# A change to a kernel

A Trainium2 kernel in raw Bass. Each change is traced through the code before it is run; then its result is given, and at the end why.

## The inputs

From the reference program:

~~~python
kernel_name = 'mk_early_fusion_embed_d1_tok_img768_r4_2223f8'
~~~

The reference program's inputs, by name, type and shape:

~~~text
x: float32 [32, 3, 84, 84]
x_txt: int32 [32, 128]
L0_tok_conv_w: float32 [192, 3, 16, 16]
L0_tok_conv_b: float32 [192]
L0_tok_pos_table: float32 [1024, 192]
L0_txt_turns: float32 [50257, 8]
L0_txt_poly_coeffs: float32 [8, 5, 192]
L0_txt_pos_table: float32 [512, 192]
L0_txt_ln_gamma: float32 [192]
L0_txt_ln_beta: float32 [192]
L0_attn_qkv_w: float32 [576, 192]
L0_attn_qkv_b: float32 [576]
L0_attn_proj_w: float32 [192, 192]
L0_attn_proj_b: float32 [192]
L0_ffn_Wg: float32 [3, 192]
L0_ffn_W1: float32 [3, 192, 768]
L0_ffn_b1: float32 [3, 768]
L0_ffn_W2: float32 [3, 768, 192]
L0_ffn_b2: float32 [3, 192]
~~~

## The kernel

This version passes the check below. Parts that the changes do not touch are left out, as marked.

~~~python
from contextlib import ExitStack
import numpy as np
import concourse.bass as bass
from concourse import mybir
ALU = mybir.AluOpType
ACT = mybir.ActivationFunctionType
F32 = mybir.dt.float32
BF16 = mybir.dt.bfloat16
F16 = mybir.dt.float16
I16 = mybir.dt.int16
U8, U16 = mybir.dt.uint8, mybir.dt.uint16
I32 = mybir.dt.int32
AX = mybir.AxisListType.X
RMAX = bass.bass_isa.ReduceOp.max
P = 128
B, NI, NT = 32, 25, 128
N = NI + NT
T = B * N
# ... lines 19 to 22 left out
G = B // 4
NTILE = B + G
H, HD = 12, 16
HT = H // 4
RT = H + HT
E, FF = 3, 768
KI = 6
FT = FF // P
# ... lines 31 to 46 left out
class Ctx:
    def __init__(self, nc, stack, dram):
        self.nc, self.stack, self.d = nc, stack, dram
        self.step_done, self.steps_done = self.sem("step_done"), 0
        self.passed = self.sem("passed")
    def sb(self, name, shape, dt=F32, stack=None):
        return (stack or self.stack).enter_context(self.nc.sbuf_tensor(name, shape, dt))
    def ps(self, name, shape, dt=F32, stack=None):
        return (stack or self.stack).enter_context(self.nc.psum_tensor(name, shape, dt))
    def sem(self, name):
        return self.stack.enter_context(self.nc.semaphore(name))
def embed(k, m):
    nc, d = k.nc, k.d
    Hres, xnT, ident = m["H"], m["xnT"], m["ident"]
# ... lines 61 to 63 left out
    with ExitStack() as st:
        sb = lambda n, s, t=F32: k.sb(n, s, t, st)
# ... lines 66 to 75 left out
        pimg, pfeat = k.ps("pimg", [P, 512], F32, st), k.ps("pfeat", [P, 512], F32, st)
        pemb = k.ps("pemb", [P, HALVES, 512], F32, st)
        ptext, pimage = k.ps("ptext", [P, 2, 512], F32, st), k.ps("pimage", [P, 512], F32, st)
        in_ids, in_ident, in_emb, in_wimg, in_conv = (k.sem(x) for x in ("in_ids", "in_ident", "in_emb", "in_wimg", "in_conv"))
        in_w, wmax_ok, lns = k.sem("in_w"), k.sem("wmax_ok"), k.sem("lns")
        m["lns"] = lns
        in_patch = [k.sem(f"in_patch{i}") for i in range(PIECES)]
        gathered = [k.sem(f"gathered{i}") for i in range(4)]
        img_acc, img_out = k.sem("img_acc"), k.sem("img_out")
        feat_set, feat_sq, feat_ok, featT_ps, featT_sb, emb_acc = (k.sem(x) for x in ("feat_set", "feat_sq", "feat_ok", "featT_ps", "featT_sb", "emb_acc"))
        stats1, aggr1, var1_ok, rstd1_ok, scaled_ok, h_ok = (
            k.sem(x) for x in ("stats1", "aggr1", "var1_ok", "rstd1_ok", "scaled_ok", "h_ok"))
        stats2, aggr2, var2_ok, rstd2_ok, shift_ok, xn_ok, xt_ps, xt_out = (
            k.sem(x) for x in ("stats2", "aggr2", "var2_ok", "rstd2_ok", "shift_ok", "xn_ok", "xt_ps", "xt_out"))
        m["norm_sems"] = stats2, aggr2, var2_ok, rstd2_ok, shift_ok, xn_ok, xt_ps
# ... lines 91 to 94 left out
        with nc.Block() as block:
            @block.sync
            def _(sp):
                sp.dma_start(ids[:, :], d["ids"]).then_inc(in_ids, 16)
                sp.dma_start(ident[:, :], d["ident"]).then_inc(in_ident, 16)
# ... lines 100 to 143 left out
            def _(pe):
                pe.wait_ge(in_ident, 16)
                pe.wait_ge(in_emb, 64)
                def embedding(g):
# ... lines 148 to 150 left out
                    for h in range(2):
                        mm = pe.transpose(pfeat[:, h * P:(h + 1) * P], feat[:, 4 * g + 2 * h:4 * g + 2 * h + 2, :].rearrange("p b f -> p (b f)"), ident[:, :])
# ... lines 153 to 163 left out
                    for half in range(2):
# ... lines 165 to 169 left out
                        pe.matmul(pair, ident[:, :], postxt[:, :], start=False, stop=True).then_inc(emb_acc, 1)
                def turn(g):
                    pe.wait_ge(xn_ok, g + 1)
                    if g > 0:
                        pe.wait_ge(xt_out, g)
                    for kt in range(2):
                        for w in range(4):
                            pe.transpose(ptext[0:CK[kt], kt, w * P:(w + 1) * P], xn[:, g % 2, w, kt * P:kt * P + CK[kt]], ident[:, :])
                        mm = pe.transpose(pimage[0:CK[kt], kt * P:(kt + 1) * P], xn[:, g % 2, 4, kt * P:kt * P + CK[kt]], ident[:, :])
                    mm.then_inc(xt_ps, 1)
                embedding(0)
                for g in range(G):
                    if g + 1 < G:
                        embedding(g + 1)
                    if g > 0:
                        turn(g - 1)
                turn(G - 1)
            @block.scalar
            def _(act):
# ... lines 189 to 193 left out
                def normalize(g):
                    act.wait_ge(shift_ok, g + 1)
                    if g >= 2:
                        act.wait_ge(xt_ps, g - 1)
# ... lines 198 to 201 left out
                def collect(g):
                    act.wait_ge(xt_ps, g + 1)
# ... lines 204 to 223 left out
            def _(v):
# ... lines 225 to 231 left out
                v.memset(m["ones"][:, :], 1.0)
                v.memset(ep[:, :, :, :], -BIG)
                v.wait_ge(in_ident, 16)
                v.tensor_copy(m["identb"][:, :], ident[:, :])
# ... lines 236 to 256 left out
                def statistics2(g):
                    v.wait_ge(h_ok, 4 * g + 4)
# ... lines 259 to 264 left out
                def affine(g):
# ... lines 266 to 268 left out
                    for w in range(4):
                        v.wait_ge(scaled_ok, 4 * g + w + 1)
                        v.scalar_tensor_tensor(Hres[:, 4 * g + w, :], Hres[:, 4 * g + w, :], rstd1[:, g, w:w + 1], beta[:, :], ALU.mult, ALU.add).then_inc(h_ok, 1)
# ... lines 272 to 308 left out
def wait_apart(eng, sem, value, passed):
    eng.wait_ge(sem, value)
    eng.sem_inc(passed, 1)
def chained(k, eng):
    def link(ins):
        k.steps_done += 1
        ins.then_inc(k.step_done, 1)
        eng.wait_ge(k.step_done, k.steps_done)
# ... lines 317 to 324 left out
def quant_inputs(k, m):
    nc, d = k.nc, k.d
    xnT, ident, xqT, wqT, wdT = m["xnT"], m["ident"], m["xqT"], m["wqT"], m["wdT"]
    wp, ones, csrow, ep = m["wp"], m["ones"], m["csrow"], m["ends"]
    with ExitStack() as st:
        sb = lambda n, s, t=F32: k.sb(n, s, t, st)
# ... lines 331 to 338 left out
        pcs, pw = k.ps("pcs", [P, 512], F32, st), k.ps("pw", [P, 3, 1024], BF16, st)
        lns = m["lns"]
        gmax_ok, csd, csps, xr, xred, wready, wps, x_ok = (
            k.sem(x) for x in ("gmax_ok", "csd", "csps", "xr", "xred", "wready", "wps", "x_ok"))
        m["extremes"] = xr, xred
        packed = xnT[:, 1, 0:T // 2]
        with nc.Block() as block:
# ... lines 346 to 369 left out
            def _(pe):
                pe.wait_ge(csd, 1)
                for kt in range(2):
                    mm = pe.matmul(pcs[:, kt * P:kt * P + CK[kt]], ones[:, :], diag[:, kt, 0:CK[kt]], start=True, stop=True)
# ... lines 374 to 383 left out
            def _(v):
# ... lines 385 to 397 left out
                for kt in range(2):
                    ins = v.tensor_scalar(diag[:, kt, :], ident[:, :], cs[:, kt:kt + 1], None, ALU.mult)
# ... lines 400 to 420 left out
                for half, rows in enumerate((low, high)):
# ... lines 422 to 426 left out
def range_h(k, m):
    nc = k.nc
    xqT, wqT, wdT = m["xqT"], m["wqT"], m["wdT"]
    TILES, NCH, W, SLOTS, LAG = 5, 6, T // 12, 4, 2
    UNITS = NCH * TILES
    with ExitStack() as st:
        sb = lambda n, s, t=F32: k.sb(n, s, t, st)
# ... lines 434 to 436 left out
        ph = k.ps("ph", [P, SLOTS, 2, 512], F32, st)
        prod, seen, parted, split, gap_ok = (k.sem(x) for x in ("h_prod", "h_seen", "h_parted", "h_split", "h_gap_ok"))
# ... lines 439 to 441 left out
        with nc.Block() as block:
            @block.tensor
            def _(pe):
                for s in range(SLOTS):
                    pe.matmul(ph[:, s, 0, 0:W], wdT[:, 0, 0:P], xqT[:, 0, 0:W], start=True, stop=True)
                def differences(n):
# ... lines 448 to 452 left out
                    if n >= SLOTS:
                        pe.wait_ge(seen, n - SLOTS + 2)
                    for kt in range(2):
                        mm = pe.matmul(ph[:, n % SLOTS, 1, 0:W], wdT[:, kt, t * P:(t + 1) * P], gap[:, kt, i * W:(i + 1) * W],
                                       start=(kt == 0), stop=(kt == 1), skip_group_check=True)
                    mm.then_inc(parted, 1)
                def extremes(n):
                    i, t = divmod(n, TILES)
                    pe.wait_ge(split, n + 1)
                    low, high = (ph[:, n % SLOTS, e, 0:W] for e in range(2))
# ... lines 463 to 481 left out
            def _(act):
                act.activation(minus[:, :, :], wdT[:, :, :], ACT.Copy, scale=-1.0)
                for n in range(UNITS):
                    act.wait_ge(parted, n + 1)
                    act.activation(ph[:, n % SLOTS, :, 0:W], ph[:, n % SLOTS, 1, 0:W].unsqueeze(1).to_broadcast([P, 2, W]), ACT.Relu).then_inc(split, 1)
            @block.vector
            def _(v):
# ... lines 489 to 496 left out
                for n in range(UNITS):
                    i, t = divmod(n, TILES)
                    v.wait_ge(prod, n + 1)
                    v.tensor_reduce(ends[:, :, t, i], ph[:, n % SLOTS, :, 0:W], AX, ALU.max).then_inc(seen, 1)
# ... lines 501 to 511 left out
def quant_qkv(k, m):
    nc, d = k.nc, k.d
    xqT, xqI, wqT, qk, vt, vi = (m[x] for x in ("xqT", "xqI", "wqT", "qk", "vt", "vi"))
    NCH, W = B // 2, 2 * N
    with ExitStack() as st:
        sb = lambda n, s, t=F32: k.sb(n, s, t, st)
        qi = sb("qi", [P, 2, 3, W], I16)
        ones, diag, rows, ident = sb("ones_v", [P, P]), sb("diag_v", [P, 2, 3, P]), sb("rows_v", [P, 2, C]), m["ident"]
        vf, v16, unit = sb("vf", [P, 2, 2, C]), sb("v16", [P, 2, 2, C], I16), sb("v_unit", [P, 1])
        unit_twice = sb("v_unit_twice", [P, 1])
        pq, pv = k.ps("pq", [P, 2, 3, 512], F32, st), k.ps("pv", [P, 2, 512], F32, st)
        q_prod, q_int, q_done, diag_ok, row_ps, v_prod, v_scaled, v_int, v_done, vrows, unit_set = (
            k.sem(x) for x in ("q_prod", "q_int", "q_done", "diag_ok", "row_ps", "v_prod", "v_scaled", "v_int", "v_done", "vrows", "unit_set"))
# ... lines 525 to 530 left out
        with nc.Block() as block:
            @block.tensor
            def _(pe):
# ... lines 534 to 548 left out
                for j in range(2):
                    for t in range(3):
                        mm = pe.matmul(pv[:, j, t * P:(t + 1) * P], ones[:, :], diag[:, j, t, :], start=True, stop=True)
                mm.then_inc(row_ps, 1)
                def body(i, z):
# ... lines 554 to 556 left out
                    if not (isinstance(i, int) and i == NCH - 1):
# ... lines 558 to 577 left out
            def _(v):
# ... lines 579 to 583 left out
                link(v.memset(ones[:, :], 1.0))
                for j, col in enumerate((m["ap"], m["biasp"])):
                    for t in range(3):
                        ins = v.tensor_scalar(diag[:, j, t, :], ident[:, :], col[:, 6 + t:7 + t], None, ALU.mult)
# ... lines 588 to 623 left out
class Stage:
    def __init__(self, k, m, name):
        self.m = m
        self.kb, self.qb = m["kb"], m["qb"]
        self.loaded = [k.sem(f"{name}_loaded{i}") for i in range(2)]
        self.scored = k.sem(name + "_scored")
    def free(self, eng, n, u):
        if not (isinstance(n, int) and n < 2):
            eng.wait_ge(self.scored, (n - 1) * (RT // 3))
    def load(self, sp, n, u):
        self.free(sp, n, u)
        for j in range(4):
            r = slice(32 * j, 32 * j + 32)
            sp.dma_start(self.kb[r, u, :, j, :], self.m["qk"][r, n, HT:2 * HT, :]).then_inc(self.loaded[u], 16)
            sp.dma_start(self.qb[r, u, :, j, :], self.m["qk"][r, n, 0:HT, IW:N]).then_inc(self.loaded[u], 16)
    def ready(self, pe, n, half, u):
        pe.wait_ge(self.loaded[u], (half + 1) * 128)
    def scores_at(self, pe, n, u, i, bank, top=None, pick=None):
# ... lines 642 to 650 left out
def range_scores(k, m):
    W, RING, SLOTS = N // 2 + 1, 4, 4
    with ExitStack() as st:
        sb = lambda n, s, t=F32: k.sb(n, s, t, st)
        kbflat, qb = sb("rs_kb", [P, RING * HT * 4 * N], BF16), sb("rs_qb", [P, RING, HT, 4, 32], BF16)
        kb = kbflat[:, :].rearrange("p (u t j n) -> p u t j n", u=RING, t=HT, j=4)
        nq, nqb = sb("rs_minus_q", [P, RING, HT, NT], BF16), sb("rs_minus_qb", [P, RING, HT, 4, 32], BF16)
        zero, ends = sb("rs_zero", [P, 5 * W], BF16), sb("rs_ends", [P, 2, B, RT])
        con, ident, pick, qk = m["con"], m["ident"], m["pick"], m["qk"]
        mm1, mm2, own = sb("sm1", [P, 2]), sb("sm2", [P, 2]), sb("pick_own", [P, RT])
        banks = k.ps("rs_banks", [P, SLOTS, 2, 512], F32, st)
        cleared, placed, negated, parted, split, summed, seen, turned = (
            k.sem("rs_" + x) for x in ("cleared", "placed", "negated", "parted", "split", "summed", "seen", "turned"))
        sr, sred = m["extremes"]
        kb_in = [k.sem(f"rs_kb_in{u}") for u in range(RING)]
        vbd, own_ok = m["vbd"], k.sem("pick_own_ok")
        CLEARED = 4
        def rows(eng, body, last=0):
            for u in range(RING):
                body(u, u)
            with eng.Fori(1, B // RING - last) as i:
                for u in range(RING):
                    body(i * RING + u, u)
            for u in range(RING * last):
                body(B - RING + u, u)
        def early(n, count):
            return isinstance(n, int) and n < count
        slot = lambda u, b: (3 * u + b) % SLOTS
        columns = lambda bank: bank[:, 0:5 * W]
        with k.nc.Block() as block:
            @block.gpsimd
            def _(pool):
# ... lines 683 to 686 left out
                def place(n, u):
                    if not early(n, RING):
                        pool.wait_ge(summed, (n - RING) * 3 + 3)
# ... lines 690 to 694 left out
                    wait_apart(pool, placed, n * 4 + 4, k.passed)
# ... lines 696 to 701 left out
            def _(sp):
                sp.wait_ge(cleared, CLEARED)
                def load(n, u):
                    if not early(n, RING):
                        sp.wait_ge(summed, (n - RING) * 3 + 3)
# ... lines 707 to 714 left out
            def _(act):
                def negate(n, u):
                    if not early(n, RING):
                        act.wait_ge(summed, (n - RING) * 3 + 3)
                    act.activation(nq[:, u, :, :], qk[:, n, 0:HT, 0:NT], ACT.Copy, scale=-1.0).then_inc(negated, 1)
                def body(n, u):
                    if not (isinstance(n, int) and n + 1 == B):
                        negate(n + 1, (u + 1) % RING)
# ... lines 723 to 740 left out
            def _(pe):
                pe.wait_ge(cleared, CLEARED)
                for s in range(SLOTS):
# ... lines 744 to 748 left out
                def parts(bank):
                    return bank[:, 0:4 * W].rearrange("p (j n) -> p j n", n=W), bank[:, 4 * W:5 * W]
                def differences(n, u, b):
                    if b == 0:
                        pe.wait_ge(kb_in[u], (n - u) * 16 + 64)
                        pe.wait_ge(placed, n * 4 + 4)
                        pe.wait_ge(negated, n + 1)
                        pe.wait_ge(turned, n + 1)
                    if not (isinstance(n, int) and 3 * n + b < SLOTS):
                        pe.wait_ge(seen, n * 3 + b + 1 - SLOTS)
                    for i, (out, (q, minus, keys)) in enumerate(zip(parts(banks[:, slot(u, b), 1, :]), operands(n, u, b))):
# ... lines 760 to 762 left out
                def extremes(n, u, b):
                    pe.wait_ge(split, n * 3 + b + 1)
                    low, high = (parts(banks[:, slot(u, b), i, :]) for i in range(2))
# ... lines 766 to 768 left out
                    mm.then_inc(summed, 1)
                def body(n, u):
                    for b in range(3):
# ... lines 772 to 774 left out
                        elif not early(n, 1):
                            extremes(n - 1, (u - 1) % RING, b + 1)
                rows(pe, body)
                for b in (1, 2):
                    extremes(B - 1, (B - 1) % RING, b)
            @block.vector
            def _(v):
# ... lines 782 to 785 left out
                v.tensor_tensor(own[:, :], ident[:, 0:RT], ident[:, RT:2 * RT], ALU.add).then_inc(own_ok, 1)
                v.wait_ge(own_ok, 2)
                v.tensor_tensor(own[:, :], own[:, :], ident[:, 2 * RT:3 * RT], ALU.add).then_inc(own_ok, 1)
                v.memset(vbd[:, :, :, :, :], 0.0).then_inc(own_ok, 1)
                def body(n, u):
                    for b in range(3):
                        v.wait_ge(summed, n * 3 + b + 1)
# ... lines 793 to 827 left out
def attention(k, m):
# ... lines 829 to 833 left out
    with ExitStack() as st:
        sb = lambda n, s, t=F32: k.sb(n, s, t, st)
# ... lines 836 to 854 left out
        banks, rem = k.ps("at_banks", [P, 3, 512], F32, st), k.ps("at_rem", [P, 2, 512], F32, st)
        pT, po = k.ps("at_pT", [P, 2, 1024], BF16, st), k.ps("at_out", [P, 512], F32, st)
        sem = lambda *names: (k.sem("at_" + y) for y in names)
        set_up, top_first, topT_ps, topT_sb = sem("set_up", "top_first", "topT_ps", "topT_sb")
        words_set, evicted, oct_done, pw_done, rem_done, sq_done = sem("words_set", "evicted", "oct_done", "pw_done", "rem_done", "sq_done")
        e_done, tot_done, inv_done, w_done, y_done, i_done = sem("e_done", "tot_done", "inv_done", "w_done", "y_done", "i_done")
        pi_done, pj_index, pk_done, pj_done, tr_done, ev_done, pv_done, out_done = sem(
            "pi_done", "pj_index", "pk_done", "pj_done", "tr_done", "ev_done", "pv_done", "out_done")
        pj_loaded = k.sem("pj_loaded")
        vs_in, top_in = ([k.sem(f"at_{x}{u}") for u in range(2)] for x in ("vs_in", "top_in"))
        halves = (slice(0, HALF), slice(HALF, RT))
        flat = lambda a, r: a[:, r, :].rearrange("p w n -> p (w n)")
        bank = lambda a, b: a[:, 3 * b:3 * b + 3, :].rearrange("p w n -> p (w n)")
# ... lines 868 to 875 left out
        def batch(i, kk, lag):
            if isinstance(i, int) and not 0 <= i * 2 + kk - lag < B:
                return None
            return i * 2 + kk - lag, (kk - lag) % 2, i + (kk - lag) // 2
        def first(n, count):
            return isinstance(n, int) and n < count
        def chunks_at(i, kk):
            if not isinstance(i, int) or i > 0:
# ... lines 884 to 888 left out
        with k.nc.Block() as block:
# ... lines 890 to 921 left out
            def _(pe):
# ... lines 923 to 949 left out
                def turn(n, u, which):
                    for g in which:
                        pe.wait_ge(i_done, n * 2 + min(g, 1) + 1)
                        if g == GROUPS - 1:
                            pe.wait_ge(pi_done, n + 1)
                        slot = (u + g) % 2
                        if first(n, 1) and g < 2:
                            pe.wait_ge(topT_sb, 3 + slot)
                        else:
                            pe.wait_ge(ev_done, n * GROUPS + g - 1)
                        for j in range(6):
                            t = 6 * g + j
                            src = high[:, t, 0:NT] if t < RT else pi[:, 4 * (t - RT):4 * (t - RT) + 4, :].rearrange("p j n -> p (j n)")
                            mm = pe.transpose(pT[:, slot, j * P:(j + 1) * P], src, identb[:, :])
                        mm.then_inc(tr_done, 1)
# ... lines 965 to 982 left out
                def body(i, kk):
# ... lines 984 to 989 left out
                    if last is not None:
                        turn(last[0], last[1], (0, 1))
                    if nxt is not None:
                        scores(*nxt, (0,))
                    if last is not None:
                        turn(last[0], last[1], (2,))
# ... lines 996 to 1006 left out
            def _(act):
# ... lines 1008 to 1049 left out
                def body(i, kk):
# ... lines 1051 to 1060 left out
                    for h, which in enumerate(((0, 1), (2, 3, 4))):
# ... lines 1062 to 1073 left out
            def _(v):
# ... lines 1075 to 1092 left out
                def body(i, kk):
# ... lines 1094 to 1119 left out
                    if yb is not None:
# ... lines 1121 to 1123 left out
                        for h, half in enumerate(halves):
# ... lines 1125 to 1137 left out
                    if yb is not None:
                        for h, half in enumerate(halves):
                            wait_apart(v, y_done, nb * 2 + h + 1, k.passed)
                            v.tensor_tensor(flat(top, half).bitcast(I32), flat(top, half).bitcast(I32), flat(line, half).bitcast(I32), ALU.add).then_inc(i_done, 1)
                steps(v, body)
                raw, w16, wb, ws, wi, diag = (m["pj_" + x] for x in ("raw", "w16", "wb", "ws", "wi", "diag"))
                link(v.memset(m["pj_ones"][:, :], 1.0))
                v.wait_ge(pj_loaded, 32)
                link(v.tensor_reduce(ws[:, :], raw[:, :, :], AX, ALU.max, apply_absolute_value=True))
                link(v.tensor_scalar(ws[:, :], ws[:, :], 1e-8, 1.0 / 127.0, ALU.max, ALU.mult))
                link(v.reciprocal(wi[:, :], ws[:, :]))
                for q in range(2):
                    link(v.tensor_scalar(diag[:, q, :], m["ident"][:, :], ws[:, q:q + 1], None, ALU.mult))
# ... lines 1151 to 1155 left out
                link(v.tensor_reduce(m["pj_top"][:, :], m["qkflat"].bitcast(F32)[:, 0:seen * HT * N], AX, ALU.max))
def out_f32(m):
    return m["qkflat"].bitcast(F32)[:, 0:B // 2 * HT * N].rearrange("p (b n) -> p b n", n=HT * N)
def project(k, m):
    ident, identb, qh, qo, qp, wb, diag, brow, ones, top_out, w1h, w1l, w2h, w2l = (
        m[x] for x in ("ident", "identb", "qh", "qo", "qp", "pj_wb", "pj_diag", "pj_brow", "pj_ones", "pj_top", "w1h", "w1l", "w2h", "w2l"))
    PAIRS, CHUNKS, SLOTS = B // 2, 4, 4
    UNITS = PAIRS + G // 2
    WT = 4
    with ExitStack() as st:
        sb = lambda n, s, t=F32: k.sb(n, s, t, st)
# ... lines 1167 to 1170 left out
        mm = [sb(f"pj_mm{i}", [P, 2]) for i in range(4)]
        inv, tops, both_ends = sb("pj_inv", [P, 1]), sb("pj_tops", [P, UNITS]), sb("pj_both_ends", [2, 2])
        size = PAIRS * HT * N
        spare = lambda i: m["qkflat"][:, (2 + i) * size:(3 + i) * size]
# ... lines 1175 to 1177 left out
        w1, w2 = sb("pj_w1", [P, 2, E, FF]), sb("pj_w2", [P, E, FT, C])
        pw, pr, py = k.ps("pj_pw", [P, 1024], BF16, st), k.ps("pj_pr", [P, 512], F32, st), k.ps("pj_py", [P, SLOTS, 512], F32, st)
        wps, wdone, rps, red, redd, b_set, o_int, oq, y_acc, y_out, w_in, w_hi = (
            k.sem("pj_" + x) for x in ("wps", "wdone", "rps", "red", "redd", "b_set", "o_int", "oq", "y_acc", "y_out", "w_in", "w_hi"))
        real = out_f32(m)
        chunk = lambda a, c: a[:, c * PAIRS // CHUNKS:(c + 1) * PAIRS // CHUNKS, :, :].rearrange("p b t n -> p (b t n)")
        with k.nc.Block() as block:
            @block.sync
            def _(sp):
                sp.dma_start(w1[:, :, :, :], k.d["w1"]).then_inc(w_in, 16)
                sp.wait_ge(w_in, 16)
                sp.dma_start(w2[:, :, :, :], k.d["w2"]).then_inc(w_in, 16)
            @block.gpsimd
            def _(pool):
# ... lines 1192 to 1197 left out
                for i in range(2):
                    for e in range(E):
                        pool.tensor_tensor(w1l[:, i, e, :], w1[:, i, e, :], w1h[:, i, e, :], ALU.subtract)
                for e in range(E):
# ... lines 1202 to 1205 left out
            def _(pe):
# ... lines 1207 to 1210 left out
                for q in range(2):
                    x = pe.matmul(pr[:, q * P:q * P + CK[q]], ones[:, :], diag[:, q, 0:CK[q]], start=True, stop=True)
# ... lines 1213 to 1215 left out
                def biased(unit):
                    if unit >= SLOTS:
                        pe.wait_ge(y_out, unit - SLOTS + 1)
                    pe.matmul(py[:, unit % SLOTS, 0:2 * C], onesb[:, :], brows[:, :, :].rearrange("p w c -> p (w c)"), start=True, stop=False, skip_group_check=True)
# ... lines 1220 to 1223 left out
                for unit in range(PAIRS):
# ... lines 1225 to 1227 left out
                    for w in range(2):
                        x = row_product(py[:, unit % SLOTS, w * C:(w + 1) * C], 2 * unit + w, slice(0, NT), w == 1)
                    x.then_inc(y_acc, 1)
                for unit in range(PAIRS, UNITS):
                    biased(unit)
                    for w in range(2):
                        for j in range(4):
                            b = 8 * (unit - PAIRS) + 4 * w + j
                            x = row_product(py[32 * j:32 * j + 32, unit % SLOTS, w * C:(w + 1) * C], b, slice(IW, N), w == 1)
                    x.then_inc(y_acc, 1)
                pe.wait_ge(red, 2)
                pe.transpose(pr[0:2, 2 * P:3 * P], mm[2][:, :], ident[:, :]).then_inc(redd, 1)
                pe.wait_ge(red, 3)
                pe.matmul(pr[:, 3 * P:3 * P + 2], ones[0:2, :], both_ends[:, :], start=True, stop=True).then_inc(redd, 1)
            @block.scalar
            def _(act):
                act.wait_ge(wps, 1)
                act.activation(wT[:, :, :].rearrange("p t n -> p (t n)"), pw[:, :], ACT.Copy).then_inc(wdone, 1)
                act.wait_ge(w_in, 16)
                act.activation(w1h[:, :, :, :], w1[:, :, :, :], ACT.Copy).then_inc(w_hi, 1)
# ... lines 1248 to 1250 left out
                act.wait_ge(w_in, 32)
                act.activation(w2h[:, :, :, :], w2[:, :, :, :], ACT.Copy).then_inc(w_hi, 1)
            @block.vector
            def _(v):
                link = chained(k, v)
                flat = m["qkflat"].bitcast(F32)[:, 0:PAIRS * HT * N]
# ... lines 1257 to 1288 left out
                for unit in range(UNITS):
                    out = Y[:, 2 * unit:2 * unit + 2, :]
                    v.wait_ge(y_acc, unit + 1)
                    v.tensor_tensor_reduce(out, py[:, unit % SLOTS, 0:2 * C].rearrange("p (w c) -> p w c", c=C), both, 1.0, -BIG,
                                           ALU.mult, ALU.max, accum_out=tops[:, unit:unit + 1]).then_inc(y_out, 1)
                v.wait_ge(y_out, UNITS)
                allY = lambda a: a[:, :, :].rearrange("p t c -> p (t c)")
                link(v.tensor_reduce(mm[2][:, 0:1], tops[:, :], AX, ALU.max))
                v.tensor_reduce(mm[2][:, 1:2], allY(Y), AX, ALU.min, negate=True).then_inc(red, 1)
                v.wait_ge(redd, 2)
                link(v.tensor_reduce(mm[3][0:2, 0:1], pr[0:2, 2 * P:3 * P], AX, ALU.max))
                v.tensor_scalar(both_ends[:, :], ident[0:2, 0:2], mm[3][0:2, 0:1], None, ALU.mult).then_inc(red, 1)
# ... lines 1301 to 1306 stand in the diff
    stats, aggr, var_ok, rstd_ok, shift_ok, xn_ok, xt_ps = m["norm_sems"]
    with ExitStack() as st:
        sb = lambda n, s, t=F32: k.sb(n, s, t, st)
        flat = lambda x: m[x].rearrange("p b t j f -> p (b t j f)") if x == "vbd" else m[x].rearrange("p a b -> p (a b)")
        five = lambda x: x.rearrange("p (u w c) -> p u w c", u=2, w=5)
        y16, xn = five(flat("vbd")[:, E * FT * C:E * FT * C + 10 * C].bitcast(I16)), five(flat("line")[:, 0:10 * C])
        stat, mv = sb("f_stat", [P, 5, 6]), sb("f_mv", [P, G, 5, 2])
        var, rstd, shift, power = (sb("f_" + x, [P, G, 5]) for x in ("var", "rstd", "shift", "power"))
        minus, ones, each, wg, sums = sb("f_minus", [P, P], BF16), sb("f_ones", [32, P]), sb("f_each", [P, 5]), sb("f_wg", [P, 2, E]), sb("f_sums", [P, 2, B])
        lg, mx, tot, inv, hit, pick, spread = (sb("f_" + x, s) for x, s in (("lg", [32, E]), ("mx", [32, 1]), ("tot", [32, 1]), ("inv", [32, 1]),
# ... lines 1317 to 1324 stand in the diff
            return X[r, plane, g * 4 * N:(g + 1) * 4 * N].rearrange("p (v n) -> p v n", n=N)
        def turned(g, kt):
            u = g % 2
            return (ptx[0:CK[kt], u, kt, :].rearrange("p (v n) -> p v n", n=P),
                    pim[0:CK[kt], u, kt * P:(kt + 1) * P].rearrange("p (v n) -> p v n", n=32)[:, :, ID:32])
        with k.nc.Block() as block:
            @block.sync
            def _(sp):
                sp.dma_start(each[:, :], d["each"]).then_inc(loaded, 16)
# ... lines 1334 to 1339 stand in the diff
                pool.memset(ones[:, :], 1.0).then_inc(made, 1)
                pool.wait_ge(made, 2)
                for g in range(G):
                    pool.wait_ge(aggr, 5 * (G + g) + 5)
                    pool.tensor_scalar(var[:, g, :], mv[:, g, :, 1], 1e-5, None, ALU.add).then_inc(var_ok, 1)
                    pool.wait_ge(var_ok, G + g + 1)
                    pool.tensor_tensor(rstd[:, g, :], var[:, g, :], power[:, g, :], ALU.pow).then_inc(rstd_ok, 1)
            @block.tensor
            def _(pe):
                pe.wait_ge(made, 2)
# ... lines 1350 to 1366 stand in the diff
                        for w in range(4):
                            pe.matmul(psum[0:CK[kt], kt, 4 * g + w:4 * g + w + 1], xn[:, u, w, channels(kt)], each[:, 0:1],
                                      start=(g == 0 and kt == 0 and w == 0), stop=False, skip_group_check=True)
                        mm = pe.matmul(psum[0:CK[kt], kt, 4 * g:4 * g + 4], xn[:, u, 4, channels(kt)], each[:, 1:5], start=False, stop=True, skip_group_check=True)
                    mm.then_inc(summed, 1)
                def low_parts(g):
                    pe.wait_ge(hi_ok, g + 1)
                    for kt in range(2):
                        text, image = turned(g, kt)
                        c, hi = CK[kt], tokens(0, kt, g)
                        pe.matmul(text, minus[0:c, 0:c], hi[:, :, 0:NT], start=False, stop=True, skip_group_check=True)
                        mm = pe.matmul(image, minus[0:c, 0:c], hi[:, :, NT:N], start=False, stop=True, skip_group_check=True)
# ... lines 1379 to 1396 stand in the diff
                    u = g % 2
                    act.wait_ge(shift_ok, G + g + 1)
                    if g >= 2:
                        act.wait_ge(summed, g - 1)
                    for w in range(1, 5):
                        row = 4 * g + w if w < 4 else B + g
                        ins = act.activation(xn[:, u, w, :], Hres[:, row, :], ACT.Identity, scale=rstd[:, g, w:w + 1], bias=shift[:, g, w:w + 1])
                    ins.then_inc(xn_ok, 1)
                def parts(g, part, ready, done):
                    act.wait_ge(*ready)
                    for kt in range(2):
                        text, image = turned(g, kt)
                        out = tokens(part, kt, g)
                        act.activation(out[:, :, 0:NT], text, ACT.Copy)
                        ins = act.activation(out[:, :, NT:N], image, ACT.Copy)
                    ins.then_inc(done, 1)
                def exponential():
                    act.wait_ge(eready, 1)
                    act.activation(lg[:, :], lg[:, :], ACT.Exp, accum_out=tot[:, :]).then_inc(edone, 1)
                normalize(0)
                normalize(1)
                for g in range(G):
# ... lines 1419 to 1427 stand in the diff
                v.tensor_scalar(minus[:, :], identb[:, :], -1.0, None, ALU.mult).then_inc(negated, 1)
                def residual(g):
                    u = g % 2
                    rows = slice(4 * g, 4 * g + 4), slice(B + g, B + g + 1)
                    slots = slice(0, 4), slice(4, 5)
                    flat = lambda a, r: a[:, r, :].rearrange("p w c -> p (w c)")
                    if g >= 2:
                        v.wait_ge(h_ok, 2 * (g - 1))
                    for r, s in zip(rows, slots):
                        v.tensor_scalar(flat(y16[:, u, :, :], s), flat(Y, r), qp[:, 1:2], qp[:, 3:4], ALU.mult, ALU.min).then_inc(y_int, 1)
                    for i, (r, s) in enumerate(zip(rows, slots)):
                        v.wait_ge(y_int, 2 * g + i + 1)
                        v.scalar_tensor_tensor(flat(Hres, r), flat(y16[:, u, :, :], s), qp[:, 0:1], flat(Hres, r), ALU.mult, ALU.add).then_inc(h_ok, 1)
                def statistics(g):
                    for w in range(5):
                        if w % 4 == 0:
                            v.wait_ge(h_ok, 2 * g + w // 4 + 1)
# ... lines 1445 to 1448 left out
                def offsets(g):
                    v.wait_ge(rstd_ok, G + g + 1)
                    v.scalar_tensor_tensor(shift[:, g, :], mv[:, g, :, 0], -1.0, rstd[:, g, :], ALU.mult, ALU.mult).then_inc(shift_ok, 1)
                    if g >= 2:
                        v.wait_ge(summed, g - 1)
                    v.tensor_scalar(xn[:, g % 2, 0, :], Hres[:, 4 * g, :], mv[:, g, 0, 0:1], rstd[:, g, 0:1], ALU.subtract, ALU.mult).then_inc(xn2_ok, 1)
# ... lines 1455 to 1460 left out
                v.wait_ge(loaded, 64)
                v.wait_ge(summed, G)
                for kt in range(2):
                    ins = v.tensor_scalar(sums[0:CK[kt], kt, :], psum[0:CK[kt], kt, :], 1.0 / N, None, ALU.mult)
                ins.then_inc(gready, 1)
                v.wait_ge(gps, 1)
                link(v.tensor_reduce(mx[:, :], pg[0:32, 0:E], AX, ALU.max))
                v.tensor_scalar(lg[:, :], pg[0:32, 0:E], mx[:, 0:1], None, ALU.subtract).then_inc(eready, 1)
                v.wait_ge(edone, 1)
                link(v.reciprocal(inv[:, :], tot[:, :]))
                link(v.tensor_scalar(lg[:, :], lg[:, :], inv[:, 0:1], None, ALU.mult))
                link(v.tensor_reduce(mx[:, :], lg[:, :], AX, ALU.max))
                link(v.tensor_scalar(hit[:, :], lg[:, :], mx[:, 0:1], None, ALU.is_ge))
                for e in range(2):
# ... lines 1475 to 1488 stand in the diff
                    v.tensor_copy(gwi[r, :], every[r, 1, :].rearrange("p (g j) -> p g j", j=4)[:, :, j])
                link(v.tensor_copy(gw[:, :], every[:, 1, :]))
# ... lines 1491 to 1510 stand in the diff
            for kk in range(RING):
                body(0, kk)
            with eng.Fori(1, B // RING) as i:
                for kk in range(RING):
                    body(i, kk)
            body(B // RING, 0)
        def batch(c, kk, lag):
            kk -= lag
            if isinstance(c, int) and not 0 <= c * RING + kk < B:
                return None
            return c * RING + kk, kk % RING, c + kk // RING
        with k.nc.Block() as block:
# ... lines 1523 to 1531 stand in the diff
                    wait_apart(sp, y_out, n + 2, k.passed)
                    sp.dma_start(out[n, NI:N, :], ot[:, j, :]).then_inc(sent[j], 16)
                    if j == 3:
                        wait_apart(sp, i_out, grp + 2, k.passed)
                        for q in range(4):
                            sp.dma_start(out[grp * 4 + q, 0:NI, :], oi[32 * q + ID:32 * q + 32, :]).then_inc(image_sent, 16)
                def body(c, kk):
# ... lines 1539 to 1550 left out
            def _(pe):
                expert = lambda n: pe.value_load(sel[0:1, ds(n, 1)], min_val=0, max_val=E - 1)
                def first_product(n, kk):
                    u = kk % 2
                    pe.wait_ge(h_act, n * FT + FT)
                    pe.wait_ge(w_in[kk], (n - kk) * 8 + 32)
                    for f in range(FT):
                        o = p1[:, u, f // 3, (f % 3) * N:(f % 3 + 1) * N]
                        fs = slice(f * P, (f + 1) * P)
                        parts = ((0, 0, 0), (1, 0, 0), (0, 0, 1), (0, 1, 2), (1, 1, 2))
                        for a, (w, kt, plane) in enumerate(parts):
                            mm = pe.matmul(o, ws[:, kk, w, kt, fs], X[:, plane, ds(n * N, N)], start=(a == 0), stop=(a == len(parts) - 1))
                        if f % 3 == 2:
                            mm.then_inc(h_acc, 1)
                def second_product(n, slot, e):
# ... lines 1566 to 1568 left out
                    parts = [(a, w, f) for f in range(FT) for a, w in ((HI, w2h), (HI, w2l), (LO, w2h))]
                    for b, (a, w, f) in enumerate(parts):
                        mm = pe.matmul(p2[:, u, 0:C], gs[:, u, f, a], w[:, e, f, :], start=(b == 0), stop=(b == 3 * FT - 1))
                    wait_apart(pe, i_bias, n + 1, k.passed)
                    parts = [(w, f) for f in range(FT) for w in (w2h, w2l)]
                    for b, (w, f) in enumerate(parts):
# ... lines 1575 to 1585 left out
            def _(act):
                act.sem_inc(h_act, 2 * FT)
                with act.Fori(0, B // 2) as i:
                    for u in range(2):
                        n = i * 2 + u
                        act.wait_ge(g_room, n + 1)
                        for f in range(FT):
                            if f % 3 == 0:
                                wait_apart(act, h_acc, n * 2 + f // 3 + 1, k.passed)
# ... lines 1595 to 1597 left out
            def _(v):
# ... lines 1599 to 1606 left out
                for e in range(E):
                    weight = m["b1"][:, e, :].unsqueeze(2).to_broadcast([P, FT, B]), m["chosen"][:, e, :].unsqueeze(1).to_broadcast([P, FT, B])
# ... lines 1609 to 1614 left out
                def split(c, n, slot):
                    u = slot % 2
                    v.wait_ge(h_act, n * FT + 3 * FT)
                    if not (isinstance(c, int) and n < 2):
# ... lines 1619 to 1625 left out
                def collect(n, j, grp):
                    u, r = j % 2, slice(32 * j, 32 * j + 32)
                    e = v.value_load(sel[0:1, ds(n, 1)], min_val=0, max_val=E - 1)
# ... lines 1629 to 1635 left out
                    v.scalar_tensor_tensor(ot[:, j, :], yb[:, u, :], gw[:, ds(n, 1)], Hres[:, n, :], ALU.mult, ALU.add).then_inc(y_out, 1)
                    v.wait_ge(i_half, n + 1)
                    v.tensor_tensor(yi[r, :], p3[32:64, u, 0:C], yi[r, :], ALU.add).then_inc(i_bias, 1)
                def image(grp):
                    v.wait_ge(i_bias, grp * 4 + 6)
                    v.wait_ge(image_sent, grp * 64 + 64)
                    v.scalar_tensor_tensor(oi[:, :], yi[:, :], gwi[:, ds(grp, 1)], Hres[:, B + grp, :], ALU.mult, ALU.add).then_inc(i_out, 1)
# ... lines 1643 to 1651 left out
def build(nc, d):
    with ExitStack() as stack:
# ... lines 1654 to 1656 left out
        m["ident"] = k.sb("ident", [P, P])
# ... lines 1658 to 1662 left out
        m["qkflat"] = k.sb("qk", [P, 6 * T], BF16, att)[:, :]
        m["qk"] = m["qkflat"].rearrange("p (b t n) -> p b t n", b=B, n=N)
# ... lines 1665 to 1667 left out
        with mid:
# ... lines 1669 to 1671 left out
            spare, at = m["qkflat"][:, 4 * T:6 * T].bitcast(F32), 0
            for name, shape in (("wc", (2, 3 * C)), ("wp", (9, C)), ("wd", (5, C)), ("ones", (P,)), ("csrow", (C,))):
# ... lines 1674 to 1677 left out
            m["xnT"] = m["qkflat"][:, 0:4 * T].bitcast(F32).rearrange("p (t n) -> p t n", t=2)
# ... lines 1679 to 1682 left out
        with att:
# ... lines 1684 to 1688 left out
            for x, s, t in (("raw", [P, 2, 4 * P], F32), ("w16", [P, 2, 4 * P], I16), ("wb", [P, 2, 4 * P], BF16), ("ws", [P, 2], F32), ("wi", [P, 2], F32),
                            ("diag", [P, 2, P], F32), ("brow", [P, C], F32), ("ones", [P, P], F32), ("top", [P, 1], F32)):
# ... lines 1691 to 1695 left out
            w1 = lambda i: flat("vt")[:, i * 2 * E * FF:(i + 1) * 2 * E * FF].rearrange("p (a e f) -> p a e f", a=2, e=E)
            w2 = lambda x: flat(x)[:, 0:E * FT * C].rearrange("p (e f c) -> p e f c", e=E, f=FT)
            m["w1h"], m["w1l"], m["w2h"], m["w2l"] = w1(0), w1(1), w2("vbd"), w2("kb")
            m["Y"] = m["qkflat"][:, 0:2 * NTILE * C].bitcast(F32).rearrange("p (t c) -> p t c", c=C)
            project(k, m)
            m["X"] = k.sb("X", [P, 3, T], BF16, att2)
            m["sel"], m["gw"], m["gwi"] = k.sb("sel", [P, B], I32, att2), k.sb("gw", [P, B], F32, att2), k.sb("gwi", [P, G], F32, att2)
            m["b2"], m["b1s"] = k.sb("b2", [P, E, C], F32, att2), k.sb("b1s", [P, FT, B], F32, att2)
            m["b1"], m["chosen"] = k.sb("b1", [P, E, FT], F32, att2), k.sb("chosen", [P, E, B], F32, att2)
# ... lines 1705 to 1707 left out
def layout(i):
# ... lines 1709 to 1726 left out
    r["ident"] = np.eye(P, dtype=np.float32)
# ... lines 1728 to 1745 left out
    r["w1"] = twice(f["L0_ffn_W1"].transpose(1, 0, 2)).reshape(2, P, E, FF).transpose(1, 0, 2, 3)
    r["b1"] = f["L0_ffn_b1"].reshape(E, FT, P).transpose(2, 0, 1)
    r["w2"] = f["L0_ffn_W2"].reshape(E, FT, P, C).transpose(2, 0, 1, 3)
    wg = np.zeros((2 * P, E), np.float32)
    wg[:C] = f["L0_ffn_Wg"].T
    r["wg"] = wg.reshape(2, P, E).transpose(1, 0, 2)
# ... lines 1752 to 1756 left out
    r["b2"] = np.broadcast_to(f["L0_ffn_b2"], (P, E, C))
# ... lines 1758 to 1769 left out
~~~

## The check

Each version is built for the chip and then run in the instruction-level simulator with its race detector on. The run must end, and the outputs must be finite and agree with the reference within bounds. A version can fail by a data race, a semaphore race, a deadlock, NaN or inf, wrong values, a read of memory that it has not written, or a refusal by the build. The simulator fills memory that was never written with NaN and refuses most reads of bytes that still belong to an earlier tile.

## Change 1, to the kernel above

~~~diff
--- before.py
+++ after.py
@@ -1301,6 +1301,9 @@
                 v.wait_ge(redd, 3)
                 link(v.tensor_copy(mm[3][:, :], pr[:, 3 * P:3 * P + 2]))
                 quant_params(v, link, mm[3], qp)
+SLOTS = 4
+def first_weights(m):
+    return m["qkflat"][:, 0:SLOTS * 4 * FF].rearrange("p (s i a f) -> p s i a f", s=SLOTS, i=2, a=2)
 def ffn_inputs(k, m):
     d = k.d
     Hres, ident, identb, qp, Y, X, sel, gw, gwi = (m[x] for x in ("H", "ident", "identb", "qp", "Y", "X", "sel", "gw", "gwi"))
@@ -1317,8 +1320,10 @@
                                                                             ("hit", [32, E]), ("pick", [32, E + 1]), ("spread", [32, 5, 32])))
         ptx, pim = k.ps("f_ptx", [P, 2, 2, 512], F32, st), k.ps("f_pim", [P, 2, 512], F32, st)
         psum, pg = k.ps("f_psum", [P, 512], F32, st)[:, 0:2 * B].rearrange("p (t b) -> p t b", t=2), k.ps("f_pg", [P, 512], F32, st)
-        loaded, y_int, h_ok, made, hi_ok, lo_ps, lo_ok, summed, eready, edone, gready, gps, negated, xn2_ok = (
-            k.sem("f_" + x) for x in ("loaded", "y_int", "h_ok", "made", "hi_ok", "lo_ps", "lo_ok", "summed", "eready", "edone", "gready", "gps", "negated", "xn2_ok"))
+        loaded, y_int, h_ok, made, hi_ok, lo_ps, lo_ok, summed, eready, edone, gready, gps, negated, xn2_ok, sel_ok = (
+            k.sem("f_" + x) for x in ("loaded", "y_int", "h_ok", "made", "hi_ok", "lo_ps", "lo_ok", "summed", "eready", "edone", "gready", "gps", "negated", "xn2_ok", "sel_ok"))
+        m["w_in"] = [k.sem(f"e_w_in{j}") for j in range(SLOTS)]
+        ws = first_weights(m)
         places = ((slice(0, P), 0), (slice(0, 64), 2)), ((slice(0, P), 1), (slice(64, P), 2))
         def tokens(part, kt, g):
             r, plane = places[part][kt]
@@ -1334,6 +1339,12 @@
                 sp.dma_start(wg[:, :, :], d["wg"]).then_inc(loaded, 16)
                 sp.dma_start(m["b1"][:, :, :], d["b1"]).then_inc(loaded, 16)
                 sp.dma_start(m["b2"][:, :, :], d["b2"]).then_inc(loaded, 16)
+                sp.wait_ge(y_int, 2 * G)
+                sp.wait_ge(sel_ok, 1)
+                for n in range(SLOTS):
+                    e = sp.value_load(sel[0:1, n:n + 1], min_val=0, max_val=E - 1)
+                    for i, w in enumerate((m["w1h"], m["w1l"])):
+                        sp.dma_start(ws[:, n, i, :, :], w[:, :, e, :]).then_inc(m["w_in"][n], 16)
             @block.gpsimd
             def _(pool):
                 pool.memset(power[:, :, :], -0.5).then_inc(made, 1)
@@ -1350,17 +1361,20 @@
                 pe.wait_ge(loaded, 64)
                 pe.wait_ge(negated, 1)
                 channels = lambda kt: slice(kt * P, kt * P + CK[kt])
-                def turn(g):
-                    u = g % 2
+                def normalized(g):
                     pe.wait_ge(xn_ok, G + g + 1)
                     pe.wait_ge(xn2_ok, g + 1)
+                def turn(g, parts=(0, 1)):
+                    u = g % 2
+                    normalized(g)
                     if g >= 2:
                         pe.wait_ge(lo_ok, g - 1)
-                    for kt in range(2):
+                    for kt in parts:
                         for w in range(4):
                             pe.matmul(ptx[0:CK[kt], u, kt, w * P:(w + 1) * P], xn[:, u, w, channels(kt)], ident[:, :], start=(w == 0), stop=False, skip_group_check=True)
                         mm = pe.matmul(pim[0:CK[kt], u, kt * P:(kt + 1) * P], xn[:, u, 4, channels(kt)], ident[:, :], start=(kt == 0), stop=False, skip_group_check=True)
-                    mm.then_inc(xt_ps, 1)
+                    if parts[-1] == 1:
+                        mm.then_inc(xt_ps, 1)
                 def token_sums(g):
                     u = g % 2
                     for kt in range(2):
@@ -1379,18 +1393,24 @@
                     mm.then_inc(lo_ps, 1)
                 turn(0)
                 token_sums(0)
-                for g in range(G):
-                    if g + 1 < G:
-                        turn(g + 1)
+                for g in range(G - 2):
+                    turn(g + 1)
                     low_parts(g)
-                    if g + 1 < G:
-                        token_sums(g + 1)
+                    token_sums(g + 1)
+                normalized(G - 1)
+                token_sums(G - 1)
+                low_parts(G - 2)
+                turn(G - 1, (0,))
                 pe.wait_ge(gready, 1)
                 for kt in range(2):
                     mm = pe.matmul(pg[0:32, 0:E], sums[0:CK[kt], kt, :], wg[0:CK[kt], kt, :], start=(kt == 0), stop=(kt == 1))
                 mm.then_inc(gps, 1)
+                turn(G - 1, (1,))
                 pe.wait_ge(gready, 2)
-                pe.matmul(pg[:, 32:32 + 5 * 32], ones[:, :], spread[:, :, :].rearrange("p i b -> p (i b)"), start=True, stop=True).then_inc(gps, 1)
+                pe.matmul(pg[:, 32:64], ones[:, :], spread[:, 0, :], start=True, stop=True).then_inc(gps, 1)
+                low_parts(G - 1)
+                pe.wait_ge(gready, 3)
+                pe.matmul(pg[:, 64:64 + 4 * 32], ones[:, :], spread[:, 1:5, :].rearrange("p i b -> p (i b)"), start=True, stop=True).then_inc(gps, 1)
             @block.scalar
             def _(act):
                 def normalize(g):
@@ -1419,9 +1439,9 @@
                     parts(g, 0, (xt_ps, G + g + 1), hi_ok)
                     if g + 2 < G:
                         normalize(g + 2)
-                    if g == G - 1:
+                    parts(g, 1, (lo_ps, g + 1), lo_ok)
+                    if g == G - 2:
                         exponential()
-                    parts(g, 1, (lo_ps, g + 1), lo_ok)
             @block.vector
             def _(v):
                 link = chained(k, v)
@@ -1475,14 +1495,15 @@
                     ins = v.tensor_scalar(pick[:, e:e + 1], hit[:, e:e + 1], -1.0, 1.0 + e, ALU.mult, ALU.add)
                 link(ins)
                 link(v.tensor_tensor(hit[:, 2:3], pick[:, 0:1], pick[:, 1:2], ALU.mult))
-                link(v.tensor_scalar(spread[:, 0, :], ident[0:32, 0:32], hit[:, 2:3], None, ALU.mult))
+                v.tensor_scalar(spread[:, 0, :], ident[0:32, 0:32], hit[:, 2:3], None, ALU.mult).then_inc(gready, 1)
                 for e in range(E):
                     link(v.tensor_scalar(pick[:, e:e + 1], hit[:, 2:3], float(e), None, ALU.is_equal))
                     v.tensor_scalar(spread[:, 2 + e, :], ident[0:32, 0:32], pick[:, e:e + 1], None, ALU.mult)
                 v.tensor_scalar(spread[:, 1, :], ident[0:32, 0:32], mx[:, 0:1], None, ALU.mult).then_inc(gready, 1)
                 v.wait_ge(gps, 2)
                 every = pg[:, 32:32 + 5 * 32].rearrange("p (i b) -> p i b", i=5)
-                link(v.tensor_copy(sel[:, :], every[:, 0, :]))
+                v.tensor_copy(sel[:, :], every[:, 0, :]).then_inc(sel_ok, 1)
+                v.wait_ge(gps, 3)
                 v.tensor_copy(m["chosen"][:, :, :], every[:, 2:5, :])
                 for j in range(4):
                     r = slice(32 * j, 32 * j + 32)
@@ -1491,20 +1512,20 @@
 def experts(k, m):
     out, Hres = k.d["out"], m["H"]
     X, w1h, w1l, w2h, w2l, sel, gw, gwi, b2, b1s = (m[x] for x in ("X", "w1h", "w1l", "w2h", "w2l", "sel", "gw", "gwi", "b2", "b1s"))
-    RING = SLOTS = 4
+    RING = SLOTS
     HI, BOTH, LO = slice(0, NT), slice(IW, IW + 64), slice(N + 32, N + 32 + NT)
     with ExitStack() as st:
         sb = lambda n, s, t=F32: k.sb(n, s, t, st)
         g = m["qkflat"][:, 12288:12288 + 4 * FT * N].bitcast(F32).rearrange("p (u f n) -> p u f n", u=2, f=FT)
         gs = sb("e_gs", [P, 2, FT, N + 32 + NT], BF16)
-        ws = m["qkflat"][:, 0:SLOTS * 4 * FF].rearrange("p (s i a f) -> p s i a f", s=SLOTS, i=2, a=2)
+        ws = first_weights(m)
         rows_out = m["vi"][:, :, :].rearrange("p a b -> p (a b)").bitcast(F32).rearrange("p (t c) -> p t c", c=C)
         share = m["line"][:, :, :].rearrange("p a b -> p (a b)")[:, 0:2 * FT * B].rearrange("p (e f b) -> p e f b", e=2, f=FT)
         yb, ot, yi, oi = rows_out[:, 0:2, :], rows_out[:, 2:6, :], rows_out[:, 6, :], rows_out[:, 7, :]
         p1, p2, p3 = k.ps("e_p1", [P, 2, 2, 512], F32, st), k.ps("e_p2", [P, 2, 512], F32, st), k.ps("e_p3", [P, 2, 512], F32, st)
         h_acc, h_act, g_hi, g_split, g_room, y_acc, y_bias, y_out, i_half, i_bias, i_out = (
             k.sem("e_" + x) for x in ("h_acc", "h_act", "g_hi", "g_split", "g_room", "y_acc", "y_bias", "y_out", "i_half", "i_bias", "i_out"))
-        w_in = [k.sem(f"e_w_in{j}") for j in range(SLOTS)]
+        w_in = m["w_in"]
         sent = [k.sem(f"e_sent{j}") for j in range(4)]
         image_sent = k.sem("e_image_sent")
         def steps(eng, body):
@@ -1523,9 +1544,10 @@
             @block.sync
             def _(sp):
                 def weights(n, u):
+                    if isinstance(n, int) and n < SLOTS:
+                        return
                     e = sp.value_load(sel[0:1, ds(n, 1)], min_val=0, max_val=E - 1)
-                    if not (isinstance(n, int) and n < SLOTS):
-                        wait_apart(sp, h_acc, (n - SLOTS) * 2 + 2, k.passed)
+                    wait_apart(sp, h_acc, (n - SLOTS) * 2 + 2, k.passed)
                     for i, w in enumerate((w1h, w1l)):
                         sp.dma_start(ws[:, u, i, :, :], w[:, :, e, :]).then_inc(w_in[u], 16)
                 def rows(n, j, grp):
~~~

### Trace

Step 1, the diff in order.
(a) A module-level `SLOTS = 4` and `first_weights`, a view of `qkflat[:, 0:12288]`.
(b) New semaphore `sel_ok`, four `e_w_in` semaphores in `m["w_in"]`, view `ws`.
(c) The sync queue in `ffn_inputs` waits on `y_int` and `sel_ok`, loads four expert numbers and starts eight DMAs.
(d) PE: `turn` takes `parts`; the wait pair moves to `normalized`.
(e) PE tail reordered; the `pg` broadcast is split into columns 32:64 and 64:192.
(f) ACT: `exponential()` moves to after the second `parts` of g = 6.
(g) DVE: the `spread` plane 0 write increments `gready`; the `sel` copy increments `sel_ok`; a wait for `gps` 3 follows.
(h) `experts` reuses `ws` and `w_in`, and skips loads for n < 4.

Step 2, the prefetch destination. `ws` covers 4*4*768 = 12288 bf16 elements. `Y` lies at `qkflat[:, 0:2 * NTILE * C]`, with NTILE = 40, so the two overlap. Can a weight DMA land on `Y` before it is read? `residual` reads `Y` in two `tensor_scalar` calls per group, each `.then_inc(y_int, 1)`; 8 groups give 16. `sp.wait_ge(y_int, 2 * G)` asks for 16, so every printed `Y` read in this block has finished. In `experts`, `g` starts at element 12288, just past `ws`. Closed.

Step 3, the prefetch sources. `w1h` is written by ACT and `w1l` by pool in `project`, a preceding block. `sel` is written by `v.tensor_copy(sel[:, :], every[:, 0, :]).then_inc(sel_ok, 1)`, and `sp.wait_ge(sel_ok, 1)` stands before the first `value_load`. The loads therefore have a writer and an ordered one.

Step 4, counts on `w_in`. Each slot gets two DMAs of 16, so 32. `first_product` waits for `(n - kk) * 8 + 32`: 32 at n = kk and 64 at n = kk + 4, after the two DMAs from `weights(n, u)`. A middle trip, n = 16 with kk = 0, asks for 160 = 5 * 32. The skipped loads are exactly n = 0..3 as Python integers; runtime n starts at 4. The refill of slot u waits on `h_acc`, reaching `(n - 4) * 2 + 2`, so the former reader has finished. The semaphores come from `k.sem` on the outer stack and survive the block. Agreement throughout.

Step 5, PE loop with G = 8. The loop runs g = 0..5: turns 1..6, low parts 0..5, sums 1..6. Then `normalized(7)`, `token_sums(7)`, `low_parts(6)`, `turn(7, (0,))`, the logits matmul, `turn(7, (1,))`, the first broadcast, `low_parts(7)`, the second broadcast. Each group is turned, summed and lowered once. `token_sums(7)` reads `xn[:, 1]` after the `normalized` waits. `normalize(7)` on ACT waits for `summed` 6, given by `token_sums(5)`; that is reached before `normalized(7)`.

Step 6, the split turn. For g = 7, u = 1, `lo_ok` must be 6, so group 5's banks have been read. `pim` bank 1 takes `start=(kt == 0)`, clearing its bits; the kt = 1 piece writes other columns whose bits are clear and so overwrites. No other writer of bank 1 comes between. `xt_ps` is incremented only with the kt = 1 piece, so `parts(7, 0, ...)`, waiting for 16, does not read half a turn. Values hold.

Step 7, does anything lock up? ACT at g = 6 runs `parts(6, 0)`, `parts(6, 1)` on `lo_ps` 7, then `exponential()` on `eready`. PE gives `lo_ps` 7 in `low_parts(6)`, then `gps` 1 after `gready` 1, which needs `summed` 8, already given. DVE then gives `eready`, ACT gives `edone` and goes on to `parts(7, 0)`. PE's `turn(7, (1,))` supplies `xt_ps` 16 without needing ACT's exponential. `low_parts(7)` needs `hi_ok` 8, which follows. `gready` counts: sums 1, `spread` plane 0 gives 2, plane 1 gives 3. DVE reaches 3 before it waits for `gps` 2, and once `low_parts(7)` is past, `gps` 3 needs only `gready` 3. No cycle.

Step 8, operands of the split broadcast. `spread[:, 0, :]` is [32, 32] and goes to `pg[:, 32:64]`; planes 1:5 are 128 columns to `pg[:, 64:192]`. Plane 0 is ordered by `gready` 2. Planes 2..4 precede plane 1 on DVE's FIFO, and the increment is on plane 1, the last. The second `start=True` clears bits, not data, so columns 32:64 keep their values.

Step 9, who else touches the `pg` bank? `pg` is [P, 512] F32, one 2 KiB bank, and both broadcasts write all 128 partitions of it. DVE does `v.wait_ge(gps, 2)` and then reads `every[:, 0, :]`, columns 32:64, on all partitions. PE, after the `gps` 2 matmul, runs `low_parts(7)`, `pe.wait_ge(gready, 3)` and the matmul into columns 64:192 of the same bank. Does any wait put that matmul after the `sel` copy? `gready` 3 comes from `spread[:, 1, :]`, issued before the copy. `hi_ok` 8 comes from ACT, which after `edone` waits only on PE. The `sel` copy signals `sel_ok`, and the only printed waiter is the sync queue. Nothing holds PE back.

Step 10, is the reverse order enforced? The copy waits for `gps` 2 only; `v.wait_ge(gps, 3)` stands after it. So the DVE read and the PE write are unordered both ways. They are also close in time: completion of the plane 1 write releases PE's `gready` 3 wait and lets DVE pass to the copy, whose `gps` 2 may be long met. The columns differ, but the Trainium skill's page on PSUM says a TensorE write and a VectorE read on the same bank and quadrant collide even at disjoint columns, and it tells authors to guard by bank. The old code wrote all five planes in one matmul and read afterwards, so this exposure is new.

Step 11, remaining places. The logits read at `pg[0:32, 0:E]` by DVE finishes before `gready` 2, so the first broadcast is ordered after it. The `chosen`, `gwi` and `gw` copies come after `gps` 3, with no later PE write to `pg` printed. `psum` is read after `summed` 8, with no later write.

Step 12, weighing. The prefetch, counts, deadlock and value checks close. One fault remains: the `sel` copy from the `pg` bank against the second broadcast into it, with no ordering semaphore. It needs a check at bank level, since the bytes differ, which is the chief doubt. The forecast is a PSUM bank conflict reported as a data race.

Verdict before the run: it fails with a data race (chance of passing: 17 in 100).

### Result

The version failed with a data race.

~~~text
PsumBankConflict: PSUM bank conflict (core 0): PE WRITE(f_pg) and the earlier DVE READ(f_pg) both use PSUM bank 7, partitions 0-31, and nothing orders them: the earlier instruction is DVE instruction #1665 and engine PE is only synchronized with DVE instructions through #1664.
Prior Instruction I-7013 : DVE TensorCopy wait:S[f_gps]>=2 out=[dt.int32@sel_set:[[32, 128], [1, 32]]] in=[dt.float32@f_pg_set+32:[[512, 128], [1, 32]]]  update:S[f_sel_ok]++1
Current Instruction I-6625 :  PE Matmult wait:S[f_gready]>=3 out=[dt.float32@f_pg_set+64:[[512, 128], [1, 128]]] in=[dt.float32@f_spread_set+32:[[160, 32], [1, 128]], dt.float32@f_ones_set:[[128, 32], [1, 128]]] start_tensor_calc=True stop_tensor_calc=True tile_size=(32, 128) tile_position=(0, 0)  update:S[f_gps]++1
~~~

## Trying a fix

Steps 9 and 10 found this fault: DVE instruction #1665, the `sel` copy waiting for `f_gps` 2, and PE's I-6625, waiting for `f_gready` 3, share PSUM bank 7 unordered. PE is synchronized only through #1664. The second broadcast must wait for the copy's existing `sel_ok` increment.

~~~diff
--- before.py
+++ after.py
@@ -1411,4 +1411,5 @@
                 low_parts(G - 1)
                 pe.wait_ge(gready, 3)
+                pe.wait_ge(sel_ok, 1)
                 pe.matmul(pg[:, 64:64 + 4 * 32], ones[:, :], spread[:, 1:5, :].rearrange("p i b -> p (i b)"), start=True, stop=True).then_inc(gps, 1)
             @block.scalar
~~~

`sel_ok` 1 is signalled by the copy itself, so the second broadcast now follows its read of the bank. The copy needs only `gps` 2, which the first broadcast gives earlier on PE, and DVE waits for `gps` 3 afterwards, so no cycle appears. The single increment also still serves the sync queue. The remaining risk is a hidden second fault, such as a conflict in the early weight loads through lines left out. Chance of passing: 88 in 100.

The patched version passed the check.

The run confirms that one wait on the existing `sel_ok` closes the conflict, and no second fault showed; the patched version was not run on a chip. The patch cures the fault. It gives up only the chance for the second broadcast to run beside the `sel` copy. The early weight loads, the split turn and the split broadcast stay. No other printed place needs the same repair.

## Why change 1 failed

The deciding rule, in the checker's message and on the Trainium skill's PSUM page alike, goes by bank and partitions, not by bytes, so disjoint columns of `pg` give no protection. Before the change, a single matmul wrote all five planes, and the wait for `gps` 2 put every read of them after PE's last write to that bank.

On a chip an actual overlap would raise `PSUM_COLLISION` and mostly give wrong `sel` data (not run).

The trace in hindsight. The forecast was right. Steps 9 and 10 decided it, and both hold. The recount of `gready` (1, 2, 3), `gps`, `lo_ok` 6, `summed` 6 and `w_in` 160 agrees with the code. Step 4's claim about which loads are skipped leans on the left-out `body` lines of the sync queue. The result settles step 12's chief doubt: the checker does judge by bank, though the columns differ. That the prefetch, the counts and the split turn are sound is supported by the patched version, which keeps them and passes.

To carry over. When one PSUM write is split so that a reader can start on the first part, check that the second write waits for that read, or goes to another bank or to other 32-partition quadrants. Disjoint columns of one bank on the same quadrant do not separate a TensorE write from a VectorE or ScalarE access.
